# A change to a kernel

A Trainium2 kernel in raw Bass. Each change is traced through the code before it is run; then its result is given, and at the end why.

## The inputs

From the reference program:

~~~python
kernel_name = 'mk_decoder_preln_d2_seqx_r8_2e7b72'
~~~

The reference program's inputs, by name, type and shape:

~~~text
x: float32 [128, 64, 128]
ctx_1024: float32 [128, 64, 128]
mask_BxSxS2_ff0: float32 [128, 64, 64]
L0_attn_Wq: float32 [128, 1024]
L0_attn_Wkv: float32 [128, 128]
L0_attn_Wout: float32 [1024, 128]
L0_attn_bout: float32 [128]
L0_attn_rel_emb: float32 [32, 16]
L0_xattn_Wq: float32 [128, 128]
L0_xattn_bq: float32 [128]
L0_xattn_Wk: float32 [128, 128]
L0_xattn_bk: float32 [128]
L0_xattn_Wv: float32 [128, 128]
L0_xattn_bv: float32 [128]
L0_xattn_Wo: float32 [128, 128]
L0_xattn_bo: float32 [128]
L0_ffn_clip_x: float32 [1]
L0_ffn_clip_down: float32 [1]
L0_ffn_w_gate: float32 [352, 128]
L0_ffn_w_up: float32 [352, 128]
L0_ffn_w_down: float32 [128, 352]
L1_attn_norm1_w: float32 [128]
L1_attn_norm2_w: float32 [128]
L1_attn_g_wq: float32 [128, 128]
L1_attn_g_kv_down: float32 [128, 32]
L1_attn_g_k_up: float32 [32, 32]
L1_attn_g_v_up: float32 [32, 32]
L1_attn_g_wo: float32 [128, 128]
L1_attn_l_wq: float32 [128, 128]
L1_attn_l_wk: float32 [128, 32]
L1_attn_l_wv: float32 [128, 32]
L1_attn_l_wo: float32 [128, 128]
L1_xattn_Wq: float32 [128, 1024]
L1_xattn_bq: float32 [1024]
L1_xattn_Wk: float32 [128, 1024]
L1_xattn_bk: float32 [1024]
L1_xattn_Wv: float32 [128, 1024]
L1_xattn_bv: float32 [1024]
L1_xattn_Wo: float32 [1024, 128]
L1_xattn_bo: float32 [128]
L1_ffn_weight: float32 [128, 128]
L1_ffn_aux_weight1: float32 [128, 128]
L1_ffn_aux_weight2: float32 [128, 128]
L1_ffn_bias: float32 [128]
~~~

## The kernel

This version passes the check below. Parts that the changes do not touch are left out, as marked.

~~~python
from contextlib import ExitStack
import numpy as np
import concourse.bass as bass
from concourse import mybir
F32 = mybir.dt.float32
BF16 = mybir.dt.bfloat16
ALU = mybir.AluOpType
ACT = mybir.ActivationFunctionType
AX = mybir.AxisListType
P = 128
D = 128
S = 64
HEADS = 16
DH = 64
HD = 8
KVG = 4
WINDOW = 32
FF = 352
FCH = [(0, 128), (128, 128), (256, 96)]
GROUP = 4
QMAX = 127.0
MAGIC = 12582912.0
EPS_LN = 1e-5
EPS_RMS = 1e-6
NEG = -3.0e38
CONSTS = {}
def constants():
    cols, at = [], 0
    def put(name, a):
        nonlocal at
        full = np.zeros((P, a.shape[1]), np.float32)
        full[:a.shape[0]] = a
        CONSTS[name] = (at, a.shape[0], a.shape[1])
        cols.append(full)
        at += a.shape[1]
    put("ident", np.eye(P, dtype=np.float32))
    tok = np.arange(P) % S
    j = np.arange(S)
    put("causal_add", np.where(j[None, :] > tok[:, None], np.float32(NEG), np.float32(0)))
    n = np.maximum(np.arange(2 * S - 1) - (S - 1), 0)
    nf = np.maximum(n, 1).astype(np.float32)
# ... lines 42 to 50 stand in the diff
        inv = (np.float32(1.0) / np.float32(base) ** (np.arange(0, HD, 2, dtype=np.float32) / np.float32(HD))).astype(np.float32)
        freq = tok.astype(np.float32)[:, None] * inv[None, :]
        cos = np.repeat(np.cos(freq).astype(np.float32), 2, axis=1)
        sin = np.repeat(np.sin(freq).astype(np.float32), 2, axis=1)
        sin[:, 0::2] *= -1
        put(name, np.concatenate([cos, sin], axis=1))
    return np.concatenate(cols, axis=1)
constants()
CW = sum(w for _, _, w in CONSTS.values())
def after(eng, sem, t, back=0, per=1):
    if isinstance(t, int) and t - back < 0:
        return
    eng.wait_ge(sem, (t - back + 1) * per)
# ... lines 64 to 69 left out
def skewed(eng, n, pieces, unroll=2):
    deepest = max(lag for lag, _ in pieces)
    start = min(-(-(deepest + 4) // unroll) * unroll, n)
    def step(u, parity):
        for lag, piece in pieces:
            t = u - lag
            if not isinstance(t, int) or 0 <= t < n:
                piece(t, (parity - lag) % unroll)
    for u in range(start):
        step(u, u % unroll)
    if start < n:
        with eng.Fori(start // unroll, n // unroll) as i:
            for m in range(unroll):
                step(i * unroll + m, m)
    for u in range(n, n + deepest):
        step(u, u % unroll)
def tile_of(tensor, t):
    return tensor[:, t * D:(t + 1) * D] if isinstance(t, int) else tensor[:, bass.ds(t * D, D)]
def bcast(ap, pos, n):
    v = ap.unsqueeze(pos)
    shape = list(v.shape)
    shape[pos] = n
    return v.to_broadcast(shape)
def const(k, name):
    at, rows, width = CONSTS[name]
    return k["constant"][0:rows, at:at + width]
# ... lines 96 to 138 left out
def setup(k, res):
# ... lines 140 to 142 left out
    k["X"] = sb("x", [P, k["NT"] * D])
    k["H"] = sb("h", [P, k["NT"] * D])
    k["ones"] = sb("ones", [P, P])
# ... lines 146 to 152 left out
    k["a_bias"] = sb("a_bias", [P, 8, S])
# ... lines 154 to 173 left out
    with ExitStack() as ctx:
# ... lines 175 to 200 left out
        ident = const(k, "ident")
# ... lines 202 to 249 left out
        with nc.Block() as block:
            @block.sync
            def _(sp):
# ... lines 253 to 255 left out
                for c0 in range(0, k["NT"], 8):
                    n = min(8, k["NT"] - c0)
# ... lines 258 to 260 left out
                sp.wait_ge(x_loaded, 16 * -(-k["NT"] // 8))
# ... lines 262 to 267 left out
            def _(pool):
                pool.memset(k["ones"][:, :], 1.0).then_inc(cleared, 1)
# ... lines 270 to 277 left out
            def _(pe):
                pe.wait_ge(first_loaded, 32)
                toe = const(k, "toeplitz")
                for half in range(2):
                    for jj in range(S):
                        bank = pc if jj < 32 else pd
                        last = pe.matmul(bank[half * 64:half * 64 + 64, (jj % 32) * 16:(jj % 32) * 16 + 16],
                                         toe[:, S - 1 - jj:2 * S - 1 - jj], rel[:, :], start=True, stop=True)
# ... lines 286 to 288 left out
                for n, name in enumerate(("cwq", "cwk", "cwv", "cwo")):
                    pe.transpose(pa[:, n * D:(n + 1) * D], sq[name][:, :], ident)
                pe.transpose(pb[:, 0:D], sq["lw"][:, :], ident)
                pe.transpose(pb[0:32, D:2 * D], kvd[:, :], ident).then_inc(tposed, 1)
# ... lines 293 to 296 left out
                pe.matmul(pe_[:, 0:D], k["ones"][0:1, :], rows[0:1, 0, :], start=True, stop=True)
                pe.matmul(pe_[:, D:2 * D], k["ones"][0:1, :], rows[0:1, 1, :], start=True, stop=False)
                pe.matmul(pe_[:, D:2 * D], cbvB[:, :], k["c_wo"][:, :], start=False, stop=True)
                pe.matmul(pe_[:, 2 * D:3 * D], k["ones"][0:1, :], rows[0:1, 2, :], start=True, stop=False)
# ... lines 301 to 306 left out
                for n in range(6):
                    fn = FCH[n % 3][1]
                    bank = pf if n < 3 else pg
                    pe.transpose(bank[:, (n % 3) * D:(n % 3) * D + fn], fq[0:fn, n, 0:D], ident[0:fn, 0:fn])
                for c, (f0, fn) in enumerate(FCH):
                    pe.transpose(ph[0:fn, c * D:(c + 1) * D], fq[:, 6, f0:f0 + fn], ident)
                pe.matmul(ph[:, 3 * D:4 * D], k["ones"][:, :], fdiag[:, :], start=True, stop=True).then_inc(fT, 1)
            @block.vector
            def _(dve):
                dve.wait_ge(first_loaded, 32)
                dve.wait_ge(biasp, 1)
                causal = const(k, "causal_add")
                for half in range(2):
                    r = slice(half * 64, half * 64 + 64)
                    for n, bank in enumerate((pc, pd)):
                        src = bank[r, :].rearrange("p (j h e) -> p h j e", h=8, e=2)[:, :, :, half]
                        dve.scalar_tensor_tensor(out=k["a_bias"][r, :, n * 32:n * 32 + 32], in0=src, scalar=float(DH) ** 0.5,
                                                 in1=bcast(causal[r, n * 32:n * 32 + 32], 1, 8),
                                                 op0=ALU.mult, op1=ALU.add)
# ... lines 326 to 335 left out
                dve.tensor_scalar(cbvB[:, :], k["ones"][:, :], cbv[:, 0:1], None, ALU.mult).then_inc(bcol, 1)
                dve.tensor_tensor(xbvB[:, :, :], bcast(k["ones"][:, :], 1, 8), bcast(xbv[:, :], 2, P), ALU.mult).then_inc(bcol, 1)
# ... lines 338 to 348 left out
                link(dve.tensor_scalar(fscale[:, :], fmax[:, :], 1.0 / QMAX, None, ALU.mult))
                link(dve.reciprocal(finv[:, :], fscale[:, :]))
                for n, fn, w in parts:
                    ins = dve.tensor_scalar(fq[0:fn, n, 0:w], fw[0:fn, n, 0:w], finv[0:fn, n:n + 1], QMAX, ALU.mult, ALU.min)
# ... lines 353 to 361 left out
                dve.tensor_scalar(fdiag[:, :], ident, fscale[:, 6:7], None, ALU.mult).then_inc(fd, 1)
                dve.wait_ge(lat, 1)
                dve.tensor_scalar(k["s_w"][0][:, 0:D], raw_s[0][:, 0:D], nw[:, 0:1], None, ALU.mult)
                dve.tensor_scalar(k["s_w"][0][:, D:D + 64], pb[:, 256:320], nw[:, 0:1], None, ALU.mult)
                dve.tensor_scalar(k["s_w"][1][:, :], raw_s[1][:, :], nw[:, 1:2], None, ALU.mult)
# ... lines 367 to 395 left out
def norm_apply(norm, dve, src, t, s):
    after(dve, norm["rstd_done"], t)
    after(dve, norm["xT_psum"], t, 2)
    dve.tensor_scalar(norm["xn"][:, s, :], src, norm["mv"][:, s, 0:1], norm["rstd"][:, s:s + 1],
                      ALU.subtract, ALU.mult).then_inc(norm["xn_done"], 1)
def wide_attention(k, cross):
    nc, NT, X = k["nc"], k["NT"], k["X"]
    ident = const(k, "ident")
# ... lines 404 to 407 left out
    with ExitStack() as ctx:
# ... lines 409 to 413 left out
        sc = sb("sc", [P, 2, 2, 8, S])
# ... lines 415 to 418 left out
        oT = sb("oT", [P, 2, 8, 2, S])
# ... lines 420 to 431 left out
        zeroed = sem("zeroed")
        q_psum, q_done, k_done, v_psum, v_done = sem("q_psum"), sem("q"), sem("k"), sem("v_psum"), sem("v")
        s_psum, biased, max_done, shifted = sem("scores_psum"), sem("scores"), sem("row_max"), sem("shifted")
        exp_done, sum_done, inv_done, prob_done = sem("exp"), sem("row_sum"), sem("inverse"), sem("probs")
        p_psum, p_done, o_psum, o_done = sem("probsT_psum"), sem("probsT"), sem("outT_psum"), sem("outT")
        y_psum, xb_done, x_done = sem("y_psum"), sem("x_plus_bias"), sem("x")
        with nc.Block() as block:
            if cross:
                @block.sync
                def _(sp):
# ... lines 442 to 446 left out
                    skewed(sp, NT, [(0, load)])
            @block.tensor
            def _(pe):
                def turn(t, s):
# ... lines 451 to 457 left out
                    pe.transpose(misc[:, 0:P], norm["xn"][:, s, :], ident).then_inc(norm["xT_psum"], 1)
                    if cross:
                        pe.transpose(misc[:, P:2 * P], cx[:, s, :], ident).then_inc(cT_psum, 1)
# ... lines 461 to 483 left out
                def values(t, s):
# ... lines 485 to 488 left out
                def scores(t, s):
                    after(pe, q_done, t, per=4)
                    after(pe, k_done, t, per=8 if cross else 1)
                    for b in range(2):
                        for ch in range(8):
                            for half in range(2):
                                r = slice(half * 64, half * 64 + 64)
                                last = pe.matmul(qs[b][r, ch * S:(ch + 1) * S], qz[:, s, ch, b, r],
                                                 kT[:, s, ch if cross else 0, b * S:(b + 1) * S], start=True, stop=True)
                        last.then_inc(s_psum, 1)
                def turn_probs(t, s):
                    after(pe, prob_done, t)
                    if cross:
                        pe.wait_ge(k_done, 8 * (min(t + 2, NT) if isinstance(t, int) else t + 2))
                    for b in range(2):
                        after(pe, p_done, t, 1, per=2)
                        for q in range(4):
                            last = pe.transpose(pp[b][:, q * P:(q + 1) * P],
                                                sc[:, s, b, 2 * q:2 * q + 2, :].rearrange("p a b -> p (a b)"), ident)
                        last.then_inc(p_psum, 1)
                def attend(t, s):
                    if cross:
                        pe.wait_ge(v_done, 8 * (min(t + 2, NT) if isinstance(t, int) else t + 2))
                    else:
                        after(pe, v_done, t, per=4)
                    for b in range(2):
                        after(pe, o_done, t, 1, per=2)
                        pe.wait_ge(p_done, t * 2 + b + 1)
                        if cross:
                            for n in range(8):
                                for e in range(2):
                                    last = pe.matmul(oo[b][e * 64:e * 64 + 64, n * S:(n + 1) * S], vz[:, s, b, n, e, :],
                                                     pt[:, s, b, n * S:(n + 1) * S], start=True, stop=True)
# ... lines 522 to 525 left out
                def output(t, s):
# ... lines 527 to 531 left out
                    last.then_inc(y_psum, 1)
                pe.wait_ge(zeroed, 2)
                if cross:
                    skewed(pe, NT, [(4, turn_probs), (2, project_queries), (4, attend), (2, project_keys), (4, output),
                                    (2, values), (2, scores), (1, turn)])
                else:
                    skewed(pe, NT, [(4, turn_probs), (2, project_queries), (2, project_key_value), (4, attend),
                                    (2, scores), (4, output), (1, turn)])
            @block.scalar
            def _(act):
# ... lines 542 to 561 left out
                def values(t, s):
# ... lines 563 to 577 left out
                def turned(t, s):
# ... lines 579 to 585 left out
                def exponent(t, s):
# ... lines 587 to 593 left out
                def outT(t, s):
                    after(act, y_psum, t, 2)
                    for b in range(2):
                        act.wait_ge(o_psum, t * 2 + b + 1)
                        act.activation(oT[:, s, :, b, :], oo[b][:, :].rearrange("p (n i) -> p n i", i=S), ACT.Copy).then_inc(o_done, 1)
                if cross:
                    skewed(act, NT, [(4, probsT), (3, exponent), (4, outT), (2, keys), (2, values), (1, turned)])
                else:
                    skewed(act, NT, [(4, probsT), (2, queries), (2, key), (3, exponent), (4, outT), (2, values), (1, turned)])
            @block.vector
            def _(dve):
# ... lines 605 to 608 left out
                def queries(t, s):
                    after(dve, s_psum, t, 2, per=2)
                    for b in range(2):
                        dve.wait_ge(q_psum, t * 2 + b + 1)
                        for half in range(2):
                            r = slice(half * 64, half * 64 + 64)
                            for seq in range(2):
                                last = dve.tensor_tensor(qz[r, s, 4 * b:4 * b + 4, seq, half * 64:half * 64 + 64],
                                                         qs[b][r, :].rearrange("p (c q i) -> p c q i", c=4, q=2)[:, :, seq, :],
                                                         bcast(k["x_bq"][r, 4 * b:4 * b + 4], 2, S), ALU.add)
                            last.then_inc(q_done, 1)
                def softmax(t, s):
                    for b in range(2):
                        dve.wait_ge(s_psum, t * 2 + b + 1)
                        psum = qs[b][:, :].rearrange("p (c j) -> p c j", j=S)
                        m = mx[:, s, 8 * b:8 * b + 8]
                        if cross:
# ... lines 626 to 628 left out
                            dve.tensor_tensor(sc[:, s, b, :, :], psum, bcast(m, 2, S), ALU.subtract).then_inc(shifted, 1)
                        else:
                            after(dve, p_psum, t, 2, per=2)
                            dve.scalar_tensor_tensor(out=sc[:, s, b, :, :], in0=psum, scalar=scale, in1=k["a_bias"][:, :, :],
                                                     op0=ALU.mult, op1=ALU.add).then_inc(biased, 1)
# ... lines 634 to 636 left out
                            dve.tensor_tensor(sc[:, s, b, :, :], sc[:, s, b, :, :], bcast(m, 2, S), ALU.subtract).then_inc(shifted, 1)
# ... lines 638 to 643 left out
                def residual(t, s):
                    after(dve, y_psum, t)
# ... lines 646 to 650 left out
                dve.memset(qz[:, :, :, :, :], 0.0).then_inc(zeroed, 1)
                dve.memset(vz[:, :, :, :, :, :], 0.0).then_inc(zeroed, 1)
                if cross:
                    skewed(dve, NT, [(3, softmax), (2, queries), (3, sums), (0, measure), (1, apply), (3, copy_x), (4, residual)])
                else:
                    skewed(dve, NT, [(5, residual), (0, measure), (1, apply), (4, copy_x), (3, sums), (2, softmax)])
            @block.gpsimd
            def _(pool):
                def rsqrt(t, s):
                    norm_rsqrt(k, norm, pool, t, s)
                def normalise(t, s):
                    after(pool, inv_done, t)
                    v = sc[:, s, :, :, :].rearrange("p b c j -> p (b c) j")
                    pool.tensor_tensor(v, v, bcast(rs[:, s, :], 2, S), ALU.mult).then_inc(prob_done, 1)
                skewed(pool, NT, [(0, rsqrt), (3, normalise)])
def narrow_cross_attention(k):
    nc, NT, X = k["nc"], k["NT"], k["X"]
    ident = const(k, "ident")
    heads = const(k, "head_of_row")
    scale = float(HD) ** -0.5
    VW = HD + 1
    with ExitStack() as ctx:
# ... lines 673 to 676 left out
        mask = sb("mask", [P, 2, S])
        qz = sb("qz", [P, 2, 2, P])
        kt = sb("kt", [P, 2, 2, S])
        kz = sb("kz", [P, 2, 2, 8, S])
        vz = sb("vz", [P, 2, 8, 2, 2, VW])
        sc = sb("sc", [P, 2, HEADS, S])
# ... lines 683 to 694 left out
        zeroed, one = sem("zeroed"), sem("ones")
        cT_psum, cT_done, q_psum, q_done, k_done, kz_done = (sem("cT_psum"), sem("cT"), sem("qk_psum"), sem("q"),
                                                             sem("k"), sem("k_blocks"))
        v_psum, v_done, s_psum, biased, max_done, shifted = (sem("v_psum"), sem("v"), sem("scores_psum"), sem("scores"),
                                                             sem("row_max"), sem("shifted"))
        exp_done, p_psum, p_done, a_psum, inv_done, o_done = (sem("exp"), sem("probsT_psum"), sem("probsT"),
                                                              sem("av_psum"), sem("inverse"), sem("out"))
        oT_psum, oT_done, y_psum, xb_done, x_done = (sem("outT_psum"), sem("outT"), sem("y_psum"),
                                                     sem("x_plus_bias"), sem("x"))
        with nc.Block() as block:
            @block.sync
            def _(sp):
                def load(t, s):
# ... lines 708 to 711 left out
                    sp.dma_start(mask[:, s, :], k["dram"]["mask"][at, :]).then_inc(mask_in[s], 16)
                skewed(sp, NT, [(0, load)])
            @block.tensor
            def _(pe):
                def turn(t, s):
# ... lines 717 to 720 left out
                    pe.transpose(misc[:, 0:P], norm["xn"][:, s, :], ident).then_inc(norm["xT_psum"], 1)
                    pe.transpose(misc[:, P:2 * P], cx[:, s, :], ident).then_inc(cT_psum, 1)
                def project(t, s):
# ... lines 724 to 734 left out
                def project_values(t, s):
                    pe.wait_ge(cT_done, min(t + 2, NT) if isinstance(t, int) else t + 2)
                    after(pe, v_done, t, 1, per=4)
                    pe.matmul(misc[:, 2 * P:3 * P], cT[:, s, :], k["c_wv"][:, :], start=True, stop=True).then_inc(v_psum, 1)
                def scores(t, s):
                    after(pe, q_done, t, per=4)
                    for g in range(2):
                        pe.wait_ge(kz_done, t * 2 + g + 1)
                        after(pe, biased, t, 1, per=2)
                        pe.matmul(ss[g][:, :], qz[:, s, g, :], kz[:, s, g, :, :].rearrange("p h j -> p (h j)"),
                                  start=True, stop=True).then_inc(s_psum, 1)
                def turn_probs(t, s):
                    after(pe, exp_done, t)
                    for b in range(2):
                        after(pe, p_done, t, 1, per=2)
                        for n in range(4):
                            h = 8 * b + 2 * n
                            last = pe.transpose(pp[b][:, n * P:(n + 1) * P],
                                                sc[:, s, h:h + 2, :].rearrange("p a b -> p (a b)"), ident)
                        last.then_inc(p_psum, 1)
                def attend(t, s):
# ... lines 756 to 764 left out
                def turn_out(t, s):
                    after(pe, o_done, t)
                    after(pe, x_done, t, 1)
                    pe.transpose(yy[:, 0:P], o[:, s, :, :].rearrange("p h d -> p (h d)"), ident).then_inc(oT_psum, 1)
                def output(t, s):
                    after(pe, oT_done, t)
                    pe.matmul(yy[:, P:2 * P], oT[:, s, :], k["c_wo"][:, :], start=True, stop=True).then_inc(y_psum, 1)
                pe.wait_ge(zeroed, 3)
                pe.wait_ge(one, 2)
                skewed(pe, NT, [(6, turn_out), (5, turn_probs), (6, output), (2, project), (3, project_values), (5, attend),
                                (3, scores), (1, turn)])
            @block.scalar
            def _(act):
                def turned(t, s):
# ... lines 779 to 782 left out
                def values(t, s):
# ... lines 784 to 790 left out
                def exponent(t, s):
# ... lines 792 to 798 left out
                def outT(t, s):
                    after(act, oT_psum, t)
                    act.activation(oT[:, s, :], yy[:, 0:P], ACT.Copy).then_inc(oT_done, 1)
                def queries_keys(t, s):
# ... lines 803 to 810 left out
                    for b in range(2):
                        r = slice(b * 64, b * 64 + 64)
                        for g in range(2):
                            act.activation(qz[r, s, g, b * S:b * S + S], v[r, 0, g, b, :], ACT.Identity, bias=k["c_bq"][r, g:g + 1]).then_inc(q_done, 1)
                act.wait_ge(zeroed, 3)
                act.wait_ge(one, 2)
                skewed(act, NT, [(6, outT), (5, probsT), (2, queries_keys), (3, values), (4, exponent), (1, turned)])
            @block.vector
            def _(dve):
# ... lines 820 to 823 left out
                def softmax(t, s):
                    landed(dve, mask_in, t, s)
                    after(dve, p_psum, t, 2, per=2)
                    for g in range(2):
                        dve.wait_ge(s_psum, t * 2 + g + 1)
                        dve.scalar_tensor_tensor(out=sc[:, s, 8 * g:8 * g + 8, :], in0=ss[g][:, :].rearrange("p (h j) -> p h j", j=S),
                                                 scalar=scale, in1=bcast(mask[:, s, :], 1, 8),
                                                 op0=ALU.mult, op1=ALU.add).then_inc(biased, 1)
# ... lines 832 to 834 left out
                    dve.tensor_tensor(sc[:, s, :, :], sc[:, s, :, :], bcast(mx[:, s, :], 2, S), ALU.subtract).then_inc(shifted, 1)
                def normalise(t, s):
# ... lines 837 to 841 left out
                    dve.tensor_tensor(o[:, s, :, :], v[:, :, 0:HD], bcast(rs[:, s, :], 2, HD), ALU.mult).then_inc(o_done, 1)
                def residual(t, s):
                    after(dve, y_psum, t)
# ... lines 845 to 848 left out
                dve.memset(qz[:, :, :, :], 0.0).then_inc(zeroed, 1)
                dve.memset(vz[:, :, :, :, :, :], 0.0).then_inc(zeroed, 1)
                dve.memset(kz[:, :, :, :, :], 0.0).then_inc(zeroed, 1)
                dve.wait_ge(zeroed, 3)
# ... lines 853 to 855 left out
                skewed(dve, NT, [(4, softmax), (6, residual), (0, measure), (1, apply), (5, copy_x), (5, normalise)])
            @block.gpsimd
            def _(pool):
                def rsqrt(t, s):
                    norm_rsqrt(k, norm, pool, t, s)
                def blocks(t, s):
                    after(pool, k_done, t, per=4)
                    after(pool, s_psum, t, 2, per=2)
                    for g in range(2):
                        pool.tensor_tensor(kz[:, s, g, :, :], bcast(kt[:, s, g, :], 1, 8), bcast(heads, 2, S), ALU.mult).then_inc(kz_done, 1)
                pool.wait_ge(zeroed, 3)
                skewed(pool, NT, [(0, rsqrt), (2, blocks)])
def ffn(k):
    nc, NT, X, H = k["nc"], k["NT"], k["X"], k["H"]
    ident = const(k, "ident")
    NG = NT // GROUP
    GW = GROUP * P
    with ExitStack() as ctx:
        sb, ps, sem = allocator(nc, ctx, "ff")
        HT = sb("hidden", [P, 3, NT * P])
# ... lines 876 to 889 left out
        def scale_steps(dve, n, top_ready):
# ... lines 891 to 895 left out
            dve.scalar_tensor_tensor(out=sact[:, n:n + 1], in0=sig[:, n:n + 1], scalar=1.0 / QMAX, in1=alltop[:, n:n + 1],
                                     op0=ALU.mult, op1=ALU.mult).then_inc(scales[n], 1)
# ... lines 898 to 900 left out
        with nc.Block() as block:
            @block.scalar
            def _(act):
                act.activation(sig[:, :], k["f_clip"][:, :], ACT.Exp, scale=-1.0).then_inc(e_done, 1)
                act.activation(identb[:, :], ident, ACT.Copy)
            @block.vector
            def _(dve):
# ... lines 908 to 916 left out
                def apply(g, s):
                    after(dve, rstd_done, g)
                    for n in range(GROUP):
                        t = g * GROUP + n
                        dve.tensor_scalar(tile_of(H, t), tile_of(X, t), mv[:, s, n, 0:1], rstd[:, s, n:n + 1],
                                          ALU.subtract, ALU.mult).then_inc(normed, 1)
                dve.memset(amax[:, :], 0.0).then_inc(cleared, 1)
                skewed(dve, NG, [(2, apply), (0, statistics), (0, mean_variance)])
                dve.wait_ge(normed, NT)
# ... lines 926 to 929 left out
                dve.tensor_scalar(sgate[:, :], k["f_sg"][:, :], sact[:, 0:1], None, ALU.mult)
                dve.tensor_scalar(sup[:, :], k["f_su"][:, :], sact[:, 0:1], None, ALU.mult)
            @block.gpsimd
            def _(pool):
                def rsqrt(g, s):
                    after(pool, mv_done, g, per=GROUP)
                    pool.tensor_tensor(ve[:, s, :], mv[:, s, :, 1], bcast(k["eps_ln"][:, 0], 1, GROUP), ALU.add).then_inc(ve_done, 1)
# ... lines 937 to 939 left out
                skewed(pool, NG, [(0, rsqrt)])
                pool.wait_ge(top_done, 1)
                pool.partition_all_reduce(alltop[:, 0:1], top[:, 0:1], P, bass.bass_isa.ReduceOp.max).then_inc(all_done, 1)
        with ExitStack() as c2:
# ... lines 944 to 952 left out
            g_psum, u_psum, s_done, h_done = sem2("gate_psum"), sem2("up_psum"), sem2("silu"), sem2("hidden")
# ... lines 954 to 956 left out
            with nc.Block() as block:
                @block.vector
                def _(dve):
                    def clip_high(g, s):
                        dve.tensor_scalar(xr[:, s, :], group_of(H, g), sinv[:, 0:1], QMAX, ALU.mult, ALU.min).then_inc(r1, 1)
# ... lines 962 to 968 left out
                    def hidden(c):
                        f0, fn = FCH[c]
                        def piece(g, s):
# ... lines 972 to 974 left out
                            dve.scalar_tensor_tensor(out=HT[0:fn, c, cols], in0=up[c][0:fn, :], scalar=sup[0:fn, c:c + 1],
                                                     in1=sil[0:fn, c, :], op0=ALU.mult, op1=ALU.mult).then_inc(h_done, 1)
                        return piece
                    skewed(dve, NG, [(3, hidden(0)), (0, clip_high), (3, hidden(1)), (0, clip_low), (3, hidden(2)), (0, integers)])
# ... lines 979 to 986 left out
                    dve.tensor_scalar(sdown[:, :], k["f_sd"][:, :], sact[:, 1:2], None, ALU.mult)
# ... lines 988 to 992 left out
                def _(pe):
                    def turn(g, s):
# ... lines 995 to 1006 left out
                    skewed(pe, NG, [(1, turn), (2, products)])
                @block.scalar
                def _(act):
                    def turned(g, s):
# ... lines 1011 to 1018 left out
                    skewed(act, NG, [(1, turned), (2, silu)])
        with ExitStack() as c3:
# ... lines 1021 to 1025 left out
            r1, r2, q_done, y_psum, scaled, x_done = sem3("clip_high"), sem3("rounded"), sem3("quantised"), sem3("y_psum"), sem3("scaled"), sem3("x")
            with nc.Block() as block:
                @block.vector
                def _(dve):
                    def clip_high(g, s):
                        cols = slice(g * GW, (g + 1) * GW) if isinstance(g, int) else bass.ds(g * GW, GW)
                        after(dve, q_done, g, 2, per=3)
                        for c, (f0, fn) in enumerate(FCH):
                            dve.tensor_scalar(hr[0:fn, s, c, :], HT[0:fn, c, cols], sinv[0:fn, 1:2], QMAX, ALU.mult, ALU.min).then_inc(r1, 1)
# ... lines 1035 to 1038 left out
                    def scale_down(g, s):
                        after(dve, y_psum, g)
                        dve.tensor_tensor(yt[:, s, :].rearrange("p (n c) -> p n c", n=GROUP),
                                          yp[s][:, :].rearrange("p (n c) -> p n c", n=GROUP), bcast(sdown[:, :], 1, GROUP),
                                          ALU.mult).then_inc(scaled, 1)
                    def residual_x(g, s):
                        after(dve, scaled, g)
                        dve.tensor_tensor(group_of(X, g), group_of(X, g), yt[:, s, :], ALU.add).then_inc(x_done, 1)
                    skewed(dve, NG, [(0, clip_high), (3, scale_down), (0, clip_low), (3, residual_x)])
                @block.scalar
                def _(act):
                    def integers(g, s):
                        after(act, r2, g, per=3)
                        after(act, y_psum, g, 2)
                        for c, (f0, fn) in enumerate(FCH):
                            act.activation(hq[0:fn, s, c, :], hr[0:fn, s, c, :], ACT.Copy, bias=-MAGIC).then_inc(q_done, 1)
                    skewed(act, NG, [(1, integers)])
                @block.tensor
                def _(pe):
                    def down(g, s):
                        after(pe, q_done, g, per=3)
                        after(pe, scaled, g, 2)
                        for n in range(GROUP):
                            for c, (f0, fn) in enumerate(FCH):
                                last = pe.matmul(yp[s][:, n * P:(n + 1) * P], hq[0:fn, s, c, n * P:(n + 1) * P],
                                                 k["f_wd"][0:fn, c, :], start=(c == 0), stop=(c == 2))
                        last.then_inc(y_psum, 1)
                    skewed(pe, NG, [(2, down)])
def narrow_self_attention(k, local):
# ... lines 1068 to 1074 stand in the diff
    NQK = HEADS + KVG
    with ExitStack() as ctx:
        sb, ps, sem = allocator(nc, ctx, "lo" if local else "gl")
        stats, mv = sb("stats", [P, 2, 6]), sb("mv", [P, 2, 2])
        ve, rstd = sb("ve", [P, 2]), sb("rstd", [P, 2])
        rstats, rmv = sb("rstats", [P, 2, 6]), sb("rmv", [P, 2, 2])
        ms, rms = sb("ms", [P, 2]), sb("rms", [P, 2])
        hn = sb("hn", [P, 2, D])
        hT = sb("hT", [P, 2, P])
        rc, rsn = sb("rc", [P, 2, NQK, HD]), sb("rsn", [P, 2, NQK, HD])
        rot, sq = sb("rot", [P, 2, NQK, HD]), sb("sq", [P, 2, NQK, HD])
        qk_ms, qk_r = sb("qk_ms", [P, 2, NQK]), sb("qk_r", [P, 2, NQK])
        qn = sb("qn", [P, 2, 4, 4, HD])
        kn = sb("kn", [P, 2, KVG, HD])
        qT = sb("qT", [P, 2, 2, 4, S])
        kz = sb("kz", [P, 2, 2, KVG, S])
        vz = sb("vz", [P, 4, 2, 2, 2, VW])
        pr = sb("pr", [P, 2, 8, 2, S])
        rs = sb("rs", [P, 2, HEADS])
        o = sb("o", [P, 2, HEADS, HD])
        oT = sb("oT", [P, 2, P])
        hsum = sb("hsum", [P, 2, D])
        misc, qkv, tq, tk, av, yy = ps("misc"), ps("qkv"), ps("tq"), ps("tk"), ps("av"), ps("yy")
# ... lines 1098 to 1105 stand in the diff
            if not local:
                @block.sync
                def _(sp):
                    load_late_weights(k, sp, late_loaded)
            @block.tensor
            def _(pe):
                def turn(t, four):
                    s = four % 2
                    after(pe, sg["normed"], t)
                    after(pe, sg["hT"], t, 1)
                    pe.transpose(misc[:, 0:P], hn[:, s, :], ident).then_inc(sg["hT_psum"], 1)
                def project(t, four):
# ... lines 1118 to 1123 left out
                def turn_queries_keys(t, four):
                    s = four % 2
                    after(pe, sg["qkn"], t, per=2)
                    after(pe, sg["qT"], t, 1)
                    after(pe, sg["k_blocks"], t, 1, per=KVG)
                    for r in range(4):
                        pe.transpose(tq[0:32, r * P:(r + 1) * P], qn[:, s, r, :, :].rearrange("p g d -> p (g d)"), ident)
                    pe.transpose(tk[0:32, 0:P], kn[:, s, :, :].rearrange("p g d -> p (g d)"), ident).then_inc(sg["qkT_psum"], 1)
                def scores(t, four):
                    s = four % 2
                    after(pe, sg["qT"], t)
                    after(pe, sg["k_blocks"], t, per=KVG)
                    for b in range(2):
                        after(pe, sg["exp"], t, 1, per=2)
                        for g in range(2):
                            last = pe.matmul(ss[b][:, g * 256:(g + 1) * 256],
                                             kz[:, s, b, 2 * g:2 * g + 2, :].rearrange("p g j -> p (g j)"),
                                             qT[:, s, b, :, :].rearrange("p r i -> p (r i)"), start=True, stop=True)
# ... lines 1142 to 1148 stand in the diff
                        for b in range(2):
                            last = pe.matmul(av[b * 64:b * 64 + 64, n * 2 * VW:(n + 1) * 2 * VW], pr[:, s, n, b, :],
                                             vz[:, four, n // 4, b, :, :].rearrange("p e d -> p (e d)"), start=True, stop=True)
                    last.then_inc(sg["av_psum"], 1)
                def turn_out(t, four):
                    s = four % 2
                    after(pe, sg["out"], t)
                    after(pe, sg["hsum"], t, 1)
                    pe.transpose(yy[:, 0:P], o[:, s, :, :].rearrange("p h d -> p (h d)"), ident).then_inc(sg["outT_psum"], 1)
                def output(t, four):
# ... lines 1159 to 1167 stand in the diff
                    s = four % 2
                    after(act, sg["hT_psum"], t)
                    after(act, sg["qkv_psum"], t, 2)
                    act.activation(hT[:, s, :], misc[:, 0:P], ACT.Copy).then_inc(sg["hT"], 1)
                def values(t, four):
                    s = four % 2
                    after(act, sg["sin"], t, per=2)
                    after(act, sg["av_psum"], t, 4)
                    for b in range(2):
                        for e in range(2):
                            act.activation(vz[e * 64:e * 64 + 64, four, :, b, e, 0:HD],
                                           qkv[b * 64:b * 64 + 64, D + 32:D + 64].rearrange("p (n e d) -> p n e d", n=2, e=2)[:, :, e, :],
                                           ACT.Copy).then_inc(sg["v"], 1)
                def queriesT(t, four):
                    s = four % 2
                    after(act, sg["qkT_psum"], t)
                    after(act, sg["scores_psum"], t, 2, per=2)
                    act.activation(qT[0:32, s, :, :, :].rearrange("p b r i -> p r b i"),
                                   tq[0:32, :].rearrange("p (r b i) -> p r b i", r=4, b=2), ACT.Copy).then_inc(sg["qT"], 1)
                def key_blocks(t, four):
                    s = four % 2
                    after(act, sg["qkT_psum"], t)
                    after(act, sg["scores_psum"], t, 2, per=2)
                    for g in range(KVG):
                        act.activation(kz[0:32, s, :, g, :], tk[0:32, 0:P].rearrange("p (b j) -> p b j", b=2), ACT.Copy,
                                       scale=groups[0:32, g:g + 1]).then_inc(sg["k_blocks"], 1)
                def exponent(t, four):
                    s = four % 2
                    after(act, sg["av_psum"], t, 2)
                    for b in range(2):
                        act.wait_ge(sg["scores_psum"], t * 2 + b + 1)
                        act.activation(pr[:, s, :, b, :], ss[b][:, :].rearrange("p (n i) -> p n i", i=S), ACT.Exp,
                                       scale=HD * float(HD) ** -0.5).then_inc(sg["exp"], 1)
                def outT(t, four):
                    s = four % 2
# ... lines 1203 to 1209 stand in the diff
                    s = four % 2
                    dve.bn_stats(stats[:, s, :], tile_of(X, t)).then_inc(sg["stats"], 1)
                def hidden_mean(t, four):
                    s = four % 2
                    after(dve, sg["stats"], t)
                    after(dve, sg["rstd"], t, 2)
                    gate(k, dve)
                    dve.bn_aggr(mv[:, s, :], stats[:, s, :]).then_inc(sg["mean_var"], 1)
                def normed_hidden(t, four):
                    s = four % 2
                    after(dve, sg["rstd"], t)
                    dve.tensor_scalar(tile_of(H, t), tile_of(X, t), mv[:, s, 0:1], rstd[:, s:s + 1],
                                      ALU.subtract, ALU.mult).then_inc(sg["hidden"], 1)
                def rms_measure(t, four):
                    s = four % 2
                    if not local:
                        after(dve, sg["hidden"], t)
                        gate(k, dve)
                    dve.bn_stats(rstats[:, s, :], tile_of(H, t)).then_inc(sg["rms_stats"], 1)
                def rms_mean(t, four):
# ... lines 1230 to 1233 left out
                def rms_square(t, four):
# ... lines 1235 to 1237 left out
                    dve.scalar_tensor_tensor(out=ms[:, s:s + 1], in0=rmv[:, s, 0:1], scalar=rmv[:, s, 0:1], in1=rmv[:, s, 1:2],
                                             op0=ALU.mult, op1=ALU.add).then_inc(sg["mean_square"], 1)
                def rms_apply(t, four):
# ... lines 1241 to 1243 left out
                    dve.tensor_scalar(hn[:, s, :], tile_of(H, t), rms[:, s:s + 1], None, ALU.mult).then_inc(sg["normed"], 1)
                def rotate(t, four):
                    s = four % 2
                    after(dve, sg["qkv_psum"], t)
                    qk = qkv[:, 0:NQK * HD].rearrange("p (h d) -> p h d", d=HD)
                    pairs = qkv[:, 0:NQK * HD].rearrange("p (h i two) -> p h i two", i=4, two=2)
                    dve.tensor_tensor(rc[:, s, :, :], qk, bcast(rope[:, 0:HD], 1, NQK), ALU.mult).then_inc(sg["cos"], 1)
                    sn = rsn[:, s, :, :].rearrange("p h (i two) -> p h i two", two=2)
                    sin = rope[:, HD:2 * HD].rearrange("p (i two) -> p i two", two=2)
                    for n in range(2):
                        dve.tensor_tensor(sn[:, :, :, n], pairs[:, :, :, 1 - n], bcast(sin[:, :, n], 1, NQK), ALU.mult).then_inc(sg["sin"], 1)
                def rotate_sum(t, four):
                    s = four % 2
# ... lines 1257 to 1267 stand in the diff
                    dve.tensor_tensor(sq[:, s, :, :], rot[:, s, :, :], rot[:, s, :, :], ALU.mult).then_inc(sg["squared"], 1)
                def qk_sum(t, four):
                    s = four % 2
                    after(dve, sg["squared"], t)
                    after(dve, sg["qk_r"], t, 2)
                    dve.tensor_reduce(qk_ms[:, s, :], sq[:, s, :, :], AX.X, ALU.add).then_inc(sg["qk_ms"], 1)
                def qk_apply(t, four):
                    s = four % 2
                    after(dve, sg["qk_r"], t)
                    after(dve, sg["qkT_psum"], t, 2)
                    q = rot[:, s, 0:HEADS, :].rearrange("p (g r) d -> p r g d", g=KVG)
                    r = qk_r[:, s, 0:HEADS].rearrange("p (g r) -> p r g", g=KVG)
                    dve.tensor_tensor(qn[:, s, :, :, :], q, bcast(r, 3, HD), ALU.mult).then_inc(sg["qkn"], 1)
                    dve.tensor_tensor(kn[:, s, :, :], rot[:, s, HEADS:NQK, :], bcast(qk_r[:, s, HEADS:NQK], 2, HD), ALU.mult).then_inc(sg["qkn"], 1)
                def invert_sums(t, four):
                    s = four % 2
                    after(dve, sg["av_psum"], t)
                    v = av[:, 0:HEADS * VW].rearrange("p (h d) -> p h d", d=VW)
                    dve.reciprocal(rs[:, s, :], v[:, :, HD]).then_inc(sg["inverse"], 1)
                def divide(t, four):
                    s = four % 2
                    v = av[:, 0:HEADS * VW].rearrange("p (h d) -> p h d", d=VW)
                    after(dve, sg["inverse"], t)
                    after(dve, sg["outT_psum"], t, 2)
                    dve.tensor_tensor(o[:, s, :, :], v[:, :, 0:HD], bcast(rs[:, s, :], 2, HD), ALU.mult).then_inc(sg["out"], 1)
                def residual(t, four):
                    s = four % 2
                    after(dve, sg["y_psum"], t)
                    if not local:
                        dve.tensor_tensor(tile_of(H, t), yy[:, P:2 * P], tile_of(H, t), ALU.add).then_inc(sg["hsum"], 1)
                    else:
                        dve.tensor_tensor(hsum[:, s, :], yy[:, P:2 * P], tile_of(H, t), ALU.add).then_inc(sg["hsum"], 1)
                def residual_x(t, four):
                    s = four % 2
                    if local:
                        after(dve, sg["hsum"], t)
                        dve.tensor_tensor(tile_of(X, t), hsum[:, s, :], tile_of(X, t), ALU.add).then_inc(sg["x"], 1)
                dve.memset(vz[:, :, :, :, :, :], 0.0).then_inc(sg["zeroed"], 1)
# ... lines 1306 to 1320 stand in the diff
                def rsqrt(t, four):
                    s = four % 2
                    after(pool, sg["mean_var"], t)
                    pool.tensor_tensor(ve[:, s:s + 1], mv[:, s, 1:2], k["eps_ln"][:, :], ALU.add).then_inc(sg["var_eps"], 1)
                    after(pool, sg["var_eps"], t)
                    after(pool, sg["hidden"], t, 2)
                    pool.tensor_tensor(rstd[:, s:s + 1], ve[:, s:s + 1], k["neg_half"][:, 0:1], ALU.pow).then_inc(sg["rstd"], 1)
                def rms_rsqrt(t, four):
                    s = four % 2
                    after(pool, sg["mean_square"], t)
                    pool.tensor_tensor(ms[:, s:s + 1], ms[:, s:s + 1], k["eps_rms"][:, :], ALU.add).then_inc(sg["rms_ve"], 1)
                    after(pool, sg["rms_ve"], t)
                    after(pool, sg["normed"], t, 2)
                    pool.tensor_tensor(rms[:, s:s + 1], ms[:, s:s + 1], k["neg_half"][:, 0:1], ALU.pow).then_inc(sg["rms"], 1)
                def qk_rsqrt(t, four):
# ... lines 1336 to 1339 left out
                    after(pool, sg["qkn"], t, 2, per=2)
                    pool.tensor_tensor(qk_r[:, s, :], qk_ms[:, s, :], k["neg_half"][:, 0:NQK], ALU.pow).then_inc(sg["qk_r"], 1)
                shift = 0 if local else 2
                front = [] if local else [(0, rsqrt)]
                skewed(pool, NT, front + [(shift, rms_rsqrt), (2 + shift, qk_rsqrt)], 4)
def last_layer(k):
    nc, NT, X = k["nc"], k["NT"], k["X"]
    NG, GW = NT // GROUP, GROUP * P
    ident = const(k, "ident")
    with ExitStack() as ctx:
# ... lines 1350 to 1360 left out
        xT_psum, xT_done, y_psum, tanh_done, back_psum = sem("xT_psum"), sem("xT"), sem("y_psum"), sem("tanh"), sem("back_psum")
        out_done, stored = sem("out"), [sem(f"stored{s}") for s in range(2)]
        with nc.Block() as block:
            @block.tensor
            def _(pe):
                def turn(g, s):
                    after(pe, normed, g, per=GROUP)
                    after(pe, xT_done, g, 2)
                    for n in range(GROUP):
                        last = pe.transpose(turned_ps[s][:, n * P:(n + 1) * P], xn[:, s, n, :], ident)
                    last.then_inc(xT_psum, 1)
                def product(g, s):
                    after(pe, xT_done, g)
                    after(pe, tanh_done, g, 2)
                    pe.matmul(product_ps[s][:, :], k["l_w"][:, :], xT[:, s, :], start=True, stop=True).then_inc(y_psum, 1)
                def turn_back(g, s):
                    after(pe, tanh_done, g)
                    after(pe, out_done, g, 2)
                    for n in range(GROUP):
                        last = pe.transpose(back_ps[s][:, n * P:(n + 1) * P], th[:, s, n * P:(n + 1) * P], ident)
                    last.then_inc(back_psum, 1)
                skewed(pe, NG, [(1, turn), (2, product), (3, turn_back)])
            @block.scalar
            def _(act):
                def turned(g, s):
                    after(act, xT_psum, g)
                    after(act, y_psum, g, 2)
                    act.activation(xT[:, s, :], turned_ps[s][:, :], ACT.Copy).then_inc(xT_done, 1)
                def tanh(g, s):
                    after(act, y_psum, g)
                    after(act, back_psum, g, 2)
                    act.activation(th[:, s, :], product_ps[s][:, :], ACT.Tanh, bias=k["l_bias"][:, 0:1]).then_inc(tanh_done, 1)
                skewed(act, NG, [(1, turned), (2, tanh)])
            @block.vector
            def _(dve):
# ... lines 1396 to 1404 left out
                def apply(g, s):
                    after(dve, rstd_done, g)
                    after(dve, xT_psum, g, 2)
                    for n in range(GROUP):
                        dve.tensor_scalar(xn[:, s, n, :], tile_of(X, g * GROUP + n), mv[:, s, n, 0:1], rstd[:, s, n:n + 1],
                                          ALU.subtract, ALU.mult).then_inc(normed, 1)
                def residual(g, s):
# ... lines 1412 to 1415 left out
                skewed(dve, NG, [(1, apply), (0, statistics), (4, residual), (0, mean_variance)])
            @block.gpsimd
            def _(pool):
                def rsqrt(g, s):
                    after(pool, mv_done, g, per=GROUP)
                    pool.tensor_tensor(ve[:, s, :], mv[:, s, :, 1], bcast(k["eps_ln"][:, 0], 1, GROUP), ALU.add).then_inc(ve_done, 1)
# ... lines 1422 to 1424 left out
                skewed(pool, NG, [(0, rsqrt)])
            @block.sync
            def _(sp):
# ... lines 1428 to 1432 left out
                skewed(sp, NG, [(0, store)])
# ... lines 1434 to 1441 left out
def build(nc, dram, tiles, stop=99):
    k = {"nc": nc, "dram": dram, "NT": tiles}
# ... lines 1444 to 1456 left out
def kernel(**inputs):
# ... lines 1458 to 1461 left out
    for name, a in list(inputs.items()) + [("constants", constants())]:
        a = np.ascontiguousarray(a)
# ... lines 1464 to 1466 left out
        dram["mask" if name.startswith("mask") else name] = nc.dram_tensor(
# ... lines 1468 to 1470 left out
    dram["out"] = nc.dram_tensor("out_dram", (tokens, D), F32, kind="ExternalOutput").ap()
# ... lines 1472 to 1474 left out
~~~

## The check

Each version is built for the chip and then run in the instruction-level simulator with its race detector on. The run must end, and the outputs must be finite and agree with the reference within bounds. A version can fail by a data race, a semaphore race, a deadlock, NaN or inf, wrong values, a read of memory that it has not written, or a refusal by the build. The simulator fills memory that was never written with NaN and refuses most reads of bytes that still belong to an earlier tile.

## Change 1, to the kernel above

~~~diff
--- before.py
+++ after.py
@@ -42,9 +42,9 @@
     large = 16 + (np.log(nf / np.float32(16)) / np.float32(np.log(128 / 16)) * 16).astype(np.int32)
     bucket = np.where(n < 16, n, np.minimum(large, 31))
     put("toeplitz", (np.arange(32)[:, None] == bucket[None, :]).astype(np.float32))
-    dist = j[None, :] - tok[:, None]
-    put("keep_global", (dist >= 0).astype(np.float32))
-    put("keep_local", ((dist >= 0) & (dist < WINDOW)).astype(np.float32))
+    dist = np.arange(-S, S)[:, None] - j[None, :]
+    for name, drop in (("mask_global", dist < 0), ("mask_local", (dist < 0) | (dist >= WINDOW))):
+        put(name, np.where(drop & (np.arange(P)[:, None] >= S), np.float32(NEG), np.float32(0)))
     put("head_of_row", ((np.arange(P) // HD % 8)[:, None] == np.arange(8)[None, :]).astype(np.float32))
     put("group_of_row", ((np.arange(32) // HD)[:, None] == np.arange(4)[None, :]).astype(np.float32))
     for name, base in (("rope_global", 1000000.0), ("rope_local", 10000.0)):
@@ -1068,7 +1068,7 @@
     nc, NT, X, H = k["nc"], k["NT"], k["X"], k["H"]
     ident = const(k, "ident")
     groups = const(k, "group_of_row")
-    keep = const(k, "keep_local" if local else "keep_global")
+    mask = const(k, "mask_local" if local else "mask_global")
     rope = const(k, "rope_local" if local else "rope_global")
     w, wo = k["s_w"][local], k["s_wo"][local]
     VW = HD + 1
@@ -1098,8 +1098,8 @@
         ss = [ps("ss0"), ps("ss1")]
         names = ("stats", "mean_var", "var_eps", "rstd", "hidden", "rms_stats", "rms_mean_var", "mean_square", "rms_ve",
                  "rms", "normed", "hT_psum", "hT", "qkv_psum", "cos", "sin", "rotated", "squared", "qk_ms", "qk_mse", "qk_r",
-                 "qkn", "v", "qkT_psum", "qT", "k_blocks", "scores_psum", "exp", "probs", "av_psum", "inverse", "out",
-                 "outT_psum", "outT", "y_psum", "hsum", "x", "zeroed", "ones")
+                 "qkn", "v", "qkT_psum", "qT", "k_blocks", "scores_psum", "exp", "av_psum", "inverse", "out",
+                 "outT_psum", "outT", "y_psum", "hsum", "x", "zeroed", "masked", "ones")
         sg = {n: sem(n) for n in names}
         late_loaded = sem("late_weights")
         with nc.Block() as block:
@@ -1142,7 +1142,7 @@
                         last.then_inc(sg["scores_psum"], 1)
                 def attend(t, four):
                     s = four % 2
-                    after(pe, sg["probs"], t)
+                    after(pe, sg["exp"], t, per=2)
                     after(pe, sg["v"], t, per=4)
                     after(pe, sg["out"], t, 1)
                     for n in range(8):
@@ -1159,9 +1159,9 @@
                     s = four % 2
                     after(pe, sg["outT"], t)
                     pe.matmul(yy[:, P:2 * P], oT[:, s, :], wo[:, :], start=True, stop=True).then_inc(sg["y_psum"], 1)
-                pe.wait_ge(sg["zeroed"], 3)
+                pe.wait_ge(sg["masked"], 8)
                 pe.wait_ge(sg["ones"], 2)
-                skewed(pe, NT, [(4, turn_queries_keys), (7, turn_out), (6, attend), (7, output), (2, project), (4, scores), (1, turn)], 4)
+                skewed(pe, NT, [(4, turn_queries_keys), (6, turn_out), (5, attend), (6, output), (2, project), (4, scores), (1, turn)], 4)
             @block.scalar
             def _(act):
                 def turned(t, four):
@@ -1203,7 +1203,7 @@
                     after(act, sg["outT_psum"], t)
                     act.activation(oT[:, s, :], yy[:, 0:P], ACT.Copy).then_inc(sg["outT"], 1)
                 act.wait_ge(sg["ones"], 2)
-                skewed(act, NT, [(4, queriesT), (7, outT), (4, key_blocks), (4, exponent), (2, values), (1, turned)], 4)
+                skewed(act, NT, [(4, queriesT), (6, outT), (4, key_blocks), (4, exponent), (2, values), (1, turned)], 4)
             @block.vector
             def _(dve):
                 def hidden(t, four):
@@ -1257,11 +1257,6 @@
                     after(dve, sg["sin"], t, per=2)
                     after(dve, sg["squared"], t, 2)
                     dve.tensor_tensor(rot[:, s, :, :], rc[:, s, :, :], rsn[:, s, :, :], ALU.add).then_inc(sg["rotated"], 1)
-                def drop(t, four):
-                    s = four % 2
-                    after(dve, sg["exp"], t, per=2)
-                    v = pr[:, s, :, :, :].rearrange("p n b i -> p (n b) i")
-                    dve.tensor_tensor(v, v, bcast(keep, 1, 16), ALU.mult).then_inc(sg["probs"], 1)
                 def qk_measure(t, four):
                     s = four % 2
                     after(dve, sg["rotated"], t)
@@ -1306,15 +1301,19 @@
                 dve.memset(qT[:, :, :, :, :], 0.0).then_inc(sg["zeroed"], 1)
                 dve.memset(kz[:, :, :, :, :], 0.0).then_inc(sg["zeroed"], 1)
                 dve.wait_ge(sg["zeroed"], 3)
+                for n in range(2):
+                    for b in range(2):
+                        dve.tensor_copy(qT[64:P, n, b, :, :], bcast(ident[64:P, 64:P], 1, 4)).then_inc(sg["masked"], 1)
+                        dve.tensor_copy(kz[64:P, n, b, :, :], bcast(mask[64:P, :], 1, KVG)).then_inc(sg["masked"], 1)
                 for e in range(2):
                     dve.memset(vz[e * 64:e * 64 + 64, :, :, :, e, HD].rearrange("p s n b -> p (s n) b"), 1.0).then_inc(sg["ones"], 1)
                 if local:
-                    skewed(dve, NT, [(4, qk_apply), (8, residual), (5, drop), (8, residual_x), (0, rms_measure), (6, invert_sums),
-                                     (0, rms_mean), (6, divide), (2, rotate), (0, rms_square), (2, rotate_sum),
+                    skewed(dve, NT, [(4, qk_apply), (7, residual), (0, rms_measure), (7, residual_x), (0, rms_mean), (5, invert_sums),
+                                     (5, divide), (2, rotate), (0, rms_square), (2, rotate_sum),
                                      (1, rms_apply), (2, qk_measure), (2, qk_sum)], 4)
                 else:
-                    skewed(dve, NT, [(6, qk_apply), (10, residual), (7, drop), (0, hidden), (8, invert_sums), (1, normed_hidden),
-                                     (8, divide), (0, hidden_mean), (4, rotate), (2, rms_measure), (4, rotate_sum), (2, rms_mean),
+                    skewed(dve, NT, [(6, qk_apply), (9, residual), (0, hidden), (1, normed_hidden), (7, invert_sums),
+                                     (7, divide), (0, hidden_mean), (4, rotate), (2, rms_measure), (4, rotate_sum), (2, rms_mean),
                                      (4, qk_measure), (3, rms_apply), (2, rms_square), (4, qk_sum)], 4)
             @block.gpsimd
             def _(pool):
~~~

### Trace

1. Hunks in order.
- Constants: `keep_global` and `keep_local` (128 x 64 each) give way to `mask_global` and `mask_local` (128 x 64 each).
- `narrow_self_attention` header: `keep` becomes `mask`.
- Semaphore names: "probs" leaves, "masked" enters.
- `attend`: the wait moves from `probs` to `exp`, per=2.
- PE start: waits `masked` 8 instead of `zeroed` 3. PE lags: turn_out 7→6, attend 6→5, output 7→6.
- ACT: outT lag 7→6.
- DVE: `drop` (read and write of `pr`) is removed.
- DVE prologue: eight `tensor_copy` into partitions 64..127 of `qT` and `kz`.
- DVE piece lists: new lags and order for local and global.

2. Constant values. `dist = np.arange(-S, S)[:, None] - j[None, :]` is 128 x 64, and row 64+i holds i - j. `mask_global` is NEG where j > i, and `mask_local` also where i - j >= 32. The old keep had key on the partition (`tok`) and query on the free axis, keeping query - key >= 0 and < 32. The kept set is identical. Rows 0..63 are 0. Each width stays 64, so later offsets do not move. `tok` and `j` still exist for their other users.

3. Does the matmul add the mask with the right orientation? `scores` uses `kz[:, s, b, 2*g:2*g+2, :]` (128 x 128, columns (e, j)) as stationary and `qT[:, s, b, :, :]` (128 x 256, columns (r, i)) as moving. The product is lhsT.T @ rhs. Rows 64+c contribute sum over c of mask[64+c, j] * ident[64+c, 64+i], which is mask[64+i, j]. It lands at partition e*64+j, column r*64+i, where key is the partition and query the free axis. Each column has one identity term, so NEG is added once. All other terms are 0 times a finite number. Rows 32..63 of both operands hold memset zeros, and rows 0..31 come from ACT. The values agree.

4. Shapes of the copies. `qT[64:P, n, b, :, :]` is [64, 4, 64], and `bcast(ident[64:P, 64:P], 1, 4)` is [64, 4, 64]. `kz[64:P, n, b, :, :]` is [64, 4, 64], and `bcast(mask[64:P, :], 1, KVG)` is the same. The first index n covers both slots and b both sequences, so all four (n, b) blocks of each tensor are filled. Operands are fp32 SBUF starting at partition 64 on both sides: one input, so the two-input quadrant hang does not apply. Dim 0 alone steps partitions.

5. Are the copies ordered? The DVE memsets of `vz`, `qT`, `kz` raise `zeroed` to 3, `dve.wait_ge(sg["zeroed"], 3)` comes next, and then the copies. The loops give 2*2*2 = 8 increments, matching `pe.wait_ge(sg["masked"], 8)`. PE no longer waits on `zeroed`, but it reads `vz` zeros. A copy can issue only after the DVE wait for 3, so masked = 8 carries the memsets with it; `ones` 2 also follows that wait. ACT waits only `ones` 2, and writes `qT[0:32]` and `kz[0:32]`. Those memsets are covered by the same wait, and the copies touch partitions 64..127 only. Do later ACT writes destroy the mask rows? `qT[0:32, s, ...]` and `kz[0:32, s, :, g, :]` stop at partition 31. Closed.

6. NEG through the exponent. PSUM holds about -3.0e38, inside fp32. `exponent` has `scale=HD * float(HD) ** -0.5` = 2.828, so scale * in is about -8.5e38, past the fp32 limit of 3.4e38: the intermediate is -inf. Can this become NaN? The only bias printed is the default; -inf plus 0 is -inf. The Trainium skill, under ScalarE: Activation LUTs, states that special values of x' are handled after the affine and that exp gives 0 for -Inf. The written `pr` element is therefore 0, the old exp * 0. No max is subtracted, so there is no inf - inf. Query i always keeps key i, so the denominator is positive. Whether the simulator objects to an internal overflow is not visible; the value that reaches memory is finite.

7. `pr` and the missing `drop`. Writer: ACT `exponent(t)`, two instructions, each `exp` +1. Reader: `attend(t)` with `after(pe, sg["exp"], t, per=2)`, which waits 2(t+1). For t=0 that is 2, for t=5 it is 12. Reuse: `exponent(t)` waits `av_psum` back 2, so t=2 waits 1, after attend(0) has read slot 0. The removed `probs` increments have no printed waiter left. In the omitted parts of `project`, `qk_rsqrt` and `rms_mean` none can be confirmed.

8. `vz` and `av`. `values(t)` waits `av_psum` back 4 with four slots. At u=8 it writes tile 6 in slot 2 and waits 3 (attend(2), run at PE u=7). `attend(t)` waits `out` back 1, so `av` is overwritten only after `divide(t-1)`. `invert_sums` precedes `divide`, which waits `inverse`.

9. Local deadlock check at a middle trip u.
- DVE: qk_apply(u-4) needs qk_r(u-4) from pool trip u-2 and qkT_psum(u-6) from PE trip u-2. residual(u-7) needs y_psum(u-7), PE trip u-1.
- PE: turn_queries_keys(u-4) needs that qk_apply and ACT trip u-1. turn_out(u-6) needs out(u-6), DVE trip u-1, and hsum(u-7), second on DVE this trip. attend(u-5) needs exp(u-5) (ACT u-1) and out(u-6). output(u-6) needs outT(u-6).
- ACT: queriesT(u-4) needs PE's first piece; outT(u-6) needs PE's second. Then key_blocks(u-4) frees scores(u-4), and exponent(u-4) follows with av_psum(u-6) from PE u-1.
- DVE next: invert_sums(u-5) needs attend(u-5), already reachable. divide needs outT_psum(u-7). rotate(u-2) needs project(u-2), after output(u-6). values(u-2) needs sin(u-2), after rotate.
- rms_apply(u-1) needs rms from pool trip u-1, then turn(u-1) runs last on PE and turned(u-1) last on ACT.
No cycle among printed waits.

10. Global: DVE lags are local plus 2: 6, 9, 7, 4, 3, 2, with pool shift 2, so the same graph holds at DVE trip u+2. The front: normed_hidden(v-1) needs rstd(v-1), pool trip v-1, whose wait `hidden` back 2 is tile v-3, DVE trip v-2. hidden_mean(v) waits stats(v), written by `hidden(v)` earlier in the same trip, and rstd(v-2). Moving invert_sums behind normed_hidden adds no wait in the reverse direction. `residual` writes H(v-9), long after rms_apply read it at lag 3.

11. Ends and dynamic trips. PE deepest 6: start = 12; DVE global deepest 9: 13 → 16; local 7: 11 → 12. Every dynamic t is at least start - deepest >= 4, covering back 4. The tail runs `deepest` extra trips, so tile NT-1 gets turn_out at u = NT+5 and residual at NT+6 (local). First trip: attend(0) at u=5 waits exp 2, out skipped; exponent(0) ran at u=4.

12. `yy` and `ss` banks. turn_out(t) waits hsum(t-1), so PE does not write `yy` while DVE reads it; output waits outT, so ACT's read is over. scores(t) waits `exp` for t-1 before rewriting `ss`. These guards hold at the shorter lags.

13. Weighing: no fault found. The riskiest new access is the PE read of `kz`/`qT` partitions 64..127, closed by `pe.wait_ge(sg["masked"], 8)`; the remaining risk is the internal overflow in step 6, closed by exp(-inf) = 0. The forecast is that the version passes.

Verdict before the run: it passes the check (chance of passing: 85 in 100).

### Result

The version produced NaN or inf.

~~~text
NonfiniteError: dt.float32@gl_ss0_set:[[512, 128], [1, 512]]_scaled_and_biased has 32256 nonfinite elements, 49.21875%
~~~

## Trying a fix

The message says that the scaled and biased input of an activation reading `gl_ss0`, 128 partitions by 512 elements, holds 32256 nonfinite elements, 49.21875% of 65536. That area is 16 blocks of 64 by 64, and the global mask drops 64 * 63 / 2 = 2016 pairs in each: 16 * 2016 = 32256, exactly the masked pairs. The matmul puts `NEG`, -3.0e38, there, still finite. `exponent` then applies `scale=HD * float(HD) ** -0.5`, 2.828, giving about -8.5e38, beyond fp32's 3.4e38. Step 6 computed this and dismissed it because exp(-inf) is 0; the check refuses the -inf itself. The change's `put(name, np.where(...))` set it off. The repair must supply a mask value that stays finite after scaling. Both masks come from that line, so local is mended too, and `causal_add` keeps `NEG`.

~~~diff
--- before.py
+++ after.py
@@ -45,5 +45,5 @@
     dist = np.arange(-S, S)[:, None] - j[None, :]
     for name, drop in (("mask_global", dist < 0), ("mask_local", (dist < 0) | (dist >= WINDOW))):
-        put(name, np.where(drop & (np.arange(P)[:, None] >= S), np.float32(NEG), np.float32(0)))
+        put(name, np.where(drop & (np.arange(P)[:, None] >= S), np.float32(NEG / HD), np.float32(0)))
     put("head_of_row", ((np.arange(P) // HD % 8)[:, None] == np.arange(8)[None, :]).astype(np.float32))
     put("group_of_row", ((np.arange(32) // HD)[:, None] == np.arange(4)[None, :]).astype(np.float32))
~~~

`NEG / HD` is -3.75e37, and 2.828 times that is about -1.06e38, inside fp32 with room for any ordinary score. Its exponential is still 0, so the masked probabilities and the row sums keep their values. Shapes, offsets, semaphores and space are unchanged. The remaining risk is a fault at the shorter lags that the early stop hid, in a left-out line or in the local layer; the trace found none among the printed waits. Chance of passing: 90 in 100.

The patched version passed the check.

The pass confirms that finite scaled inputs satisfy the check in both masks, and that the shorter lags hold in the simulator; the patched version was not run on a chip. The patch cures the overflow: it changes one constant for `mask_global` and `mask_local`, adds no order and gives up no part of the change. How far the mask value could grow before failing again was not tested, and scaling down the identity block copied into `qT` was not tried.

## Why change 1 failed

The rule that decides the case is that, in this check, the value an activation forms from its scale and bias must itself be finite, even where the function would map an infinity to a finite result. It comes from the failing run's message; the patched run bears it out.

Before the change, `drop` multiplied by `keep` after the exponential, so no mask constant went through `scale`.

On a chip, not run, the ScalarE page says special values are taken after the affine and that exp maps -Inf to 0. The written probabilities would then be right, so likely only the checker objects, and there the patch would leave those probabilities as they were.

The trace in hindsight. Step 6 went wrong. It computed the deciding number, then closed on the value stored in `pr`: "the value that reaches memory is finite". It left open whether the simulator objects to an inner overflow, and step 13 counted that as closed by exp(-inf) = 0. The check asks for finite outputs, but it also lists "NaN or inf" among the failures without limiting that to outputs, so an infinite scaled input had to be counted as a likely way to fail. `NEG = -3.0e38` beside `scale=HD * float(HD) ** -0.5` was enough to see the overflow before the run.

Step 3's "All other terms are 0 times a finite number" holds for the mask rows. Step 7 did not compare the exponent's input with the one it had beside `drop`. The walk of step 9 was not tested to the end by the failing run; the patched version keeps the same waits and passed.

To carry over. When a mask moves from a multiply after the exponential to an addend before it, multiply the mask constant by the activation's scale and compare with the fp32 limit. A check that forbids inf on the way fails even where exp would return 0.
